# Moving the fill of the score operand's constant rows from the Vector engine to GpSimd in the token phase

A Trainium2 kernel in raw Bass, reviewed for correctness before it was run.

## The reference

~~~python
import numpy as np
import jax
import jax.numpy as jnp
def _softmax(x, axis=-1):
    return jax.nn.softmax(x, axis=axis)
def _gelu(x):
    return jax.nn.gelu(x, approximate=True)
def _silu(x):
    return jax.nn.silu(x)
def _sigmoid(x):
    return jax.nn.sigmoid(x)
def _layernorm(x, axis=-1, eps=1e-05):
    m = jnp.mean(x, axis=axis, keepdims=True)
    v = jnp.var(x, axis=axis, keepdims=True)
    return (x - m) / jnp.sqrt(v + eps)
def _scatter_add(tgt, idx, src, axis=0):
    return tgt.at[idx].add(src)
def _segment_sum(src, seg, n):
    return jax.ops.segment_sum(src, seg, n)
kernel_name = 'mk_pixart_resid_d2_seqx_r2_9dcc82'
def setup_inputs(seed: int=0):
    np.random.seed(seed)
    _w = jnp.asarray
    def _rec_inputs():
        import jax
        import jax.numpy as jnp
        _rk = jax.random.key(seed)
        x = -0.0002928 + 1 * jax.random.normal(jax.random.fold_in(_rk, 1), (4, 2048, 512), jnp.float32)
        _lenS = 2048 - jax.random.randint(jax.random.fold_in(_rk, 7), (4,), 0, max(1, 2048 // 4) + 1, jnp.int32)
        _lenS2 = 154 - jax.random.randint(jax.random.fold_in(_rk, 8), (4,), 0, max(1, 154 // 4) + 1, jnp.int32)
        _ctx_1024P = jax.random.normal(jax.random.fold_in(_rk, 11), (4, 16, 512), jnp.float32)
        _ctx_1024c = jax.random.dirichlet(jax.random.fold_in(_rk, 511), 0.3 * jnp.ones((16,), jnp.float32), (4, 154))
        _ctx_1024t = jnp.einsum('bsk,bkd->bsd', _ctx_1024c, _ctx_1024P)
        _ctx_1024t = _ctx_1024t * jax.lax.rsqrt(jnp.mean(jnp.square(_ctx_1024t)) + 1e-12) * 0.953939
        ctx_1024 = -1.39393e-06 + 0.999914 * (_ctx_1024t + 0.3 * jax.random.normal(jax.random.fold_in(_rk, 611), (4, 154, 512), jnp.float32))
        condB_tau = jax.random.uniform(jax.random.fold_in(_rk, 12), (4,), jnp.float32, 0.0, 1.23395)
        fside_BxS2_0 = -0.00205293 + 0.99739 * jax.random.normal(jax.random.fold_in(_rk, 13), (4, 154), jnp.float32)
        return (x, ctx_1024, condB_tau, fside_BxS2_0)
    x, ctx_1024, condB_tau, fside_BxS2_0 = _rec_inputs()
    def _L0_xcond_setup():
        import jax, jax.numpy as jnp
        import numpy as np
        B, S, D, H = (2, 1024, 512, 16)
        DK = D // H
        def _split_heads(x):
            b, s, _ = x.shape
            return x.reshape(b, s, H, DK).transpose(0, 2, 1, 3)
        key = jax.random.key(seed)
        ks = jax.random.split(key, 14)
        inp = {'query': jax.random.normal(ks[0], (B, S, D), jnp.float32), 'key': jax.random.normal(ks[1], (B, S, D), jnp.float32), 'value': jax.random.normal(ks[2], (B, S, D), jnp.float32), 'tau': jax.random.uniform(ks[3], (B, 1), jnp.float32, 0.5, 1.5), 'delta': jax.random.normal(ks[4], (B, S), jnp.float32)}
        sc = 1.0 / np.sqrt(D)
        for i, name in enumerate(['q', 'k', 'v', 'o']):
            inp[f'W{name}'] = jax.random.normal(ks[5 + 2 * i], (D, D), jnp.float32) * sc
            inp[f'b{name}'] = jax.random.normal(ks[6 + 2 * i], (D,), jnp.float32) * 0.01
        return inp
    _L0_xcond_all = _L0_xcond_setup()
    _L0_xcond_in = {k: v for k, v in _L0_xcond_all.items() if k in ('Wq', 'bq', 'Wk', 'bk', 'Wv', 'bv', 'Wo', 'bo')}
    del _L0_xcond_all
    def _L0_ffn_setup():
        import jax, jax.numpy as jnp
        import numpy as np
        TOP_K = 8
        NUM_EXPERTS = 32
        CAPACITY = 512
        key = jax.random.key(seed)
        k1, k2, k3, k4 = jax.random.split(key, 4)
        B, S, H, E, F = (2, 512, 512, NUM_EXPERTS, 384)
        return {'hidden_states': jax.random.normal(k1, (B, S, H), dtype=jnp.float32), 'gate_weight': jax.random.normal(k2, (E, H), dtype=jnp.float32) * 0.02, 'gate_up_proj': jax.random.normal(k3, (E, 2 * F, H), dtype=jnp.float32) * 0.02, 'down_proj': jax.random.normal(k4, (E, H, F), dtype=jnp.float32) * 0.02}
    _L0_ffn_all = _L0_ffn_setup()
    _L0_ffn_in = {k: v for k, v in _L0_ffn_all.items() if k in ('gate_weight', 'gate_up_proj', 'down_proj')}
    del _L0_ffn_all
    def _L1_xcond_setup():
        import jax, jax.numpy as jnp
        import numpy as np
        D_MODEL = 512
        N_HEADS = 16
        key = jax.random.key(seed)
        ks = jax.random.split(key, 16)
        B, L, S, D = (4, 1024, 1024, D_MODEL)
        inp = {'q': jax.random.normal(ks[0], (B, L, D), jnp.float32), 'k': jax.random.normal(ks[1], (B, S, D), jnp.float32), 'v': jax.random.normal(ks[2], (B, S, D), jnp.float32), 'tau': jax.random.uniform(ks[3], (B, 1), jnp.float32, 0.5, 1.5), 'delta': jax.random.normal(ks[4], (B, S), jnp.float32)}
        s = 1.0 / np.sqrt(D)
        inp['Wq'] = jax.random.normal(ks[5], (D, D), jnp.float32) * s
        inp['bq'] = jnp.zeros((D,), jnp.float32)
        inp['Wk'] = jax.random.normal(ks[6], (D, D), jnp.float32) * s
        inp['bk'] = jnp.zeros((D,), jnp.float32)
        inp['Wv'] = jax.random.normal(ks[7], (D, D), jnp.float32) * s
        inp['bv'] = jnp.zeros((D,), jnp.float32)
        inp['Wo'] = jax.random.normal(ks[8], (D, D), jnp.float32) * s
        inp['bo'] = jnp.zeros((D,), jnp.float32)
        return inp
    _L1_xcond_all = _L1_xcond_setup()
    _L1_xcond_in = {k: v for k, v in _L1_xcond_all.items() if k in ('Wq', 'bq', 'Wk', 'bk', 'Wv', 'bv', 'Wo', 'bo')}
    del _L1_xcond_all
    def _L1_ffn_setup():
        import jax, jax.numpy as jnp
        import numpy as np
        DIM = 512
        NUM_HEAVY = 512
        N_ITERS = 50
        EPS = 1.0
        FETCH_K_RATIO = 9.0 / 8.0
        def rms_norm(x, gamma):
            norm = jnp.maximum(jnp.linalg.norm(x, axis=-1, keepdims=True), 1e-12)
            return x / norm * x.shape[-1] ** 0.5 * gamma
        def feed_forward(x, gamma, w1, b1, w2, b2):
            h = jax.nn.gelu(rms_norm(x, gamma) @ w1 + b1, approximate=False)
            return h @ w2 + b2
        def coor_descent(s, k, n_iters, eps):
            logk = jnp.log(jnp.asarray(k, dtype=s.dtype))
            def step(ab, _):
                a, b = ab
                sb = (s + b) / eps
                a = eps * (logk - jax.scipy.special.logsumexp(sb, axis=-1, keepdims=True))
                b = -jax.nn.relu(s + a)
                return ((a, b), None)
            a0 = jnp.zeros_like(s[..., :1])
            b0 = -s
            (a, b), _ = jax.lax.scan(step, (a0, b0), None, length=n_iters)
            return jnp.exp((s + a + b) / eps)
        key = jax.random.key(seed)
        ks = jax.random.split(key, 8)
        b, n, d = (4, 4096, DIM)
        dl, dh = (int(d * 0.5), d * 4)
        u = lambda k, shape, fan_in: jax.random.uniform(k, shape, jnp.float32, -1.0, 1.0) / np.sqrt(fan_in)
        return {'x': jax.random.normal(ks[0], (b, n, d), jnp.float32), 'routing_token': jax.random.normal(ks[1], (d,), jnp.float32), 'light_gamma': jnp.ones((d,), jnp.float32), 'light_w1': u(ks[2], (d, dl), d), 'light_b1': jnp.zeros((dl,), jnp.float32), 'light_w2': u(ks[3], (dl, d), dl), 'light_b2': jnp.zeros((d,), jnp.float32), 'heavy_gamma': jnp.ones((d,), jnp.float32), 'heavy_w1': u(ks[4], (d, dh), d), 'heavy_b1': jnp.zeros((dh,), jnp.float32), 'heavy_w2': u(ks[5], (dh, d), dh), 'heavy_b2': jnp.zeros((d,), jnp.float32)}
    _L1_ffn_all = _L1_ffn_setup()
    _L1_ffn_in = {k: v for k, v in _L1_ffn_all.items() if k in ('routing_token', 'light_gamma', 'light_w1', 'light_b1', 'light_w2', 'light_b2', 'heavy_gamma', 'heavy_w1', 'heavy_b1', 'heavy_w2', 'heavy_b2')}
    del _L1_ffn_all
    return {'x': x, 'ctx_1024': ctx_1024, 'condB_tau': condB_tau, 'fside_BxS2_0': fside_BxS2_0, 'L0_xcond_Wq': _L0_xcond_in['Wq'], 'L0_xcond_bq': _L0_xcond_in['bq'], 'L0_xcond_Wk': _L0_xcond_in['Wk'], 'L0_xcond_bk': _L0_xcond_in['bk'], 'L0_xcond_Wv': _L0_xcond_in['Wv'], 'L0_xcond_bv': _L0_xcond_in['bv'], 'L0_xcond_Wo': _L0_xcond_in['Wo'], 'L0_xcond_bo': _L0_xcond_in['bo'], 'L0_ffn_gate_weight': _L0_ffn_in['gate_weight'], 'L0_ffn_gate_up_proj': _L0_ffn_in['gate_up_proj'], 'L0_ffn_down_proj': _L0_ffn_in['down_proj'], 'L1_xcond_Wq': _L1_xcond_in['Wq'], 'L1_xcond_bq': _L1_xcond_in['bq'], 'L1_xcond_Wk': _L1_xcond_in['Wk'], 'L1_xcond_bk': _L1_xcond_in['bk'], 'L1_xcond_Wv': _L1_xcond_in['Wv'], 'L1_xcond_bv': _L1_xcond_in['bv'], 'L1_xcond_Wo': _L1_xcond_in['Wo'], 'L1_xcond_bo': _L1_xcond_in['bo'], 'L1_ffn_routing_token': _L1_ffn_in['routing_token'], 'L1_ffn_light_gamma': _L1_ffn_in['light_gamma'], 'L1_ffn_light_w1': _L1_ffn_in['light_w1'], 'L1_ffn_light_b1': _L1_ffn_in['light_b1'], 'L1_ffn_light_w2': _L1_ffn_in['light_w2'], 'L1_ffn_light_b2': _L1_ffn_in['light_b2'], 'L1_ffn_heavy_gamma': _L1_ffn_in['heavy_gamma'], 'L1_ffn_heavy_w1': _L1_ffn_in['heavy_w1'], 'L1_ffn_heavy_b1': _L1_ffn_in['heavy_b1'], 'L1_ffn_heavy_w2': _L1_ffn_in['heavy_w2'], 'L1_ffn_heavy_b2': _L1_ffn_in['heavy_b2']}
def reference(x, ctx_1024, condB_tau, fside_BxS2_0, L0_xcond_Wq, L0_xcond_bq, L0_xcond_Wk, L0_xcond_bk, L0_xcond_Wv, L0_xcond_bv, L0_xcond_Wo, L0_xcond_bo, L0_ffn_gate_weight, L0_ffn_gate_up_proj, L0_ffn_down_proj, L1_xcond_Wq, L1_xcond_bq, L1_xcond_Wk, L1_xcond_bk, L1_xcond_Wv, L1_xcond_bv, L1_xcond_Wo, L1_xcond_bo, L1_ffn_routing_token, L1_ffn_light_gamma, L1_ffn_light_w1, L1_ffn_light_b1, L1_ffn_light_w2, L1_ffn_light_b2, L1_ffn_heavy_gamma, L1_ffn_heavy_w1, L1_ffn_heavy_b1, L1_ffn_heavy_w2, L1_ffn_heavy_b2):
    import jax
    import jax.numpy as jnp
    def _L0_xcond_ref(query, key, value, tau, delta, Wq, bq, Wk, bk, Wv, bv, Wo, bo):
        import jax, jax.numpy as jnp
        import numpy as np
        B, S, D, H = (2, 1024, 512, 16)
        DK = D // H
        def _split_heads(x):
            b, s, _ = x.shape
            return x.reshape(b, s, H, DK).transpose(0, 2, 1, 3)
        q = _split_heads(query @ Wq.T + bq)
        k = _split_heads(key @ Wk.T + bk)
        v = _split_heads(value @ Wv.T + bv)
        scores = jnp.einsum('bhqd,bhkd->bhqk', q, k)
        scores = scores * tau[:, :, None, None] + delta[:, None, None, :]
        scores = scores / jnp.sqrt(jnp.asarray(DK, scores.dtype))
        p_attn = jax.nn.softmax(scores, axis=-1)
        x = jnp.einsum('bhqk,bhkd->bhqd', p_attn, v)
        x = x.transpose(0, 2, 1, 3).reshape(query.shape[0], -1, H * DK)
        return x @ Wo.T + bo
    def _L0_ffn_ref(hidden_states, gate_weight, gate_up_proj, down_proj):
        import jax, jax.numpy as jnp
        import numpy as np
        TOP_K = 8
        NUM_EXPERTS = 32
        CAPACITY = 512
        B, S, H = hidden_states.shape
        E = gate_weight.shape[0]
        N = B * S
        x = hidden_states.reshape(N, H)
        logits = x @ gate_weight.T
        probs = jax.nn.softmax(logits.astype(jnp.float32), axis=-1)
        topw, topi = jax.lax.top_k(probs, TOP_K)
        topw = topw / topw.sum(-1, keepdims=True)
        topw = topw.astype(x.dtype)
        flat_e = topi.reshape(-1)
        flat_w = topw.reshape(-1)
        flat_x = jnp.repeat(x, TOP_K, axis=0)
        oh = jax.nn.one_hot(flat_e, E, dtype=jnp.int32)
        pos = (jnp.cumsum(oh, axis=0) * oh).sum(-1) - 1
        buf = jnp.zeros((E, CAPACITY, H), x.dtype).at[flat_e, pos].set(flat_x, mode='drop')
        gu = jnp.einsum('ech,efh->ecf', buf, gate_up_proj)
        gate, up = jnp.split(gu, 2, axis=-1)
        h = jax.nn.silu(gate) * up
        eo = jnp.einsum('ecf,ehf->ech', h, down_proj)
        tok_out = eo.at[flat_e, pos].get(mode='fill', fill_value=0)
        out = (tok_out * flat_w[:, None]).reshape(N, TOP_K, H).sum(1)
        return out.reshape(B, S, H)
    def _L1_xcond_ref(q, k, v, tau, delta, Wq, bq, Wk, bk, Wv, bv, Wo, bo):
        import jax, jax.numpy as jnp
        import numpy as np
        D_MODEL = 512
        N_HEADS = 16
        B, L, D = q.shape
        S = k.shape[1]
        H = N_HEADS
        E = D // H
        qh = (q @ Wq.T + bq).reshape(B, L, H, E)
        kh = (k @ Wk.T + bk).reshape(B, S, H, E)
        vh = (v @ Wv.T + bv).reshape(B, S, H, E)
        scale = 1.0 / np.sqrt(E).astype(np.float32)
        scores = jnp.einsum('blhe,bshe->bhls', qh, kh)
        scores = scores * tau[:, None, None, :] + delta[:, None, None, :]
        a = jax.nn.softmax(scale * scores, axis=-1)
        out = jnp.einsum('bhls,bshd->blhd', a, vh).reshape(B, L, D)
        return out @ Wo.T + bo
    def _L1_ffn_ref(x, routing_token, light_gamma, light_w1, light_b1, light_w2, light_b2, heavy_gamma, heavy_w1, heavy_b1, heavy_w2, heavy_b2):
        import jax, jax.numpy as jnp
        import numpy as np
        DIM = 512
        NUM_HEAVY = 512
        N_ITERS = 50
        EPS = 1.0
        FETCH_K_RATIO = 9.0 / 8.0
        def rms_norm(x, gamma):
            norm = jnp.maximum(jnp.linalg.norm(x, axis=-1, keepdims=True), 1e-12)
            return x / norm * x.shape[-1] ** 0.5 * gamma
        def feed_forward(x, gamma, w1, b1, w2, b2):
            h = jax.nn.gelu(rms_norm(x, gamma) @ w1 + b1, approximate=False)
            return h @ w2 + b2
        def coor_descent(s, k, n_iters, eps):
            logk = jnp.log(jnp.asarray(k, dtype=s.dtype))
            def step(ab, _):
                a, b = ab
                sb = (s + b) / eps
                a = eps * (logk - jax.scipy.special.logsumexp(sb, axis=-1, keepdims=True))
                b = -jax.nn.relu(s + a)
                return ((a, b), None)
            a0 = jnp.zeros_like(s[..., :1])
            b0 = -s
            (a, b), _ = jax.lax.scan(step, (a0, b0), None, length=n_iters)
            return jnp.exp((s + a + b) / eps)
        b, n, d = x.shape
        light_out = feed_forward(x, light_gamma, light_w1, light_b1, light_w2, light_b2)
        s = jnp.einsum('bnd,d->bn', x, routing_token)
        effective_k = min(NUM_HEAVY * FETCH_K_RATIO, n)
        scores = coor_descent(s, effective_k, N_ITERS, EPS)
        sel_scores, sel_idx = jax.lax.top_k(scores, NUM_HEAVY)
        sel_scores = sel_scores + jax.lax.stop_gradient(1.0 - sel_scores)
        routed = jnp.take_along_axis(x, sel_idx[..., None], axis=1)
        routed_out = feed_forward(routed, heavy_gamma, heavy_w1, heavy_b1, heavy_w2, heavy_b2)
        routed_out = routed_out * sel_scores[..., None]
        batch_idx = jnp.arange(b)[:, None]
        heavy_out = jnp.zeros_like(x).at[batch_idx, sel_idx].set(routed_out)
        return light_out + heavy_out
    x = x + _L0_xcond_ref(_layernorm(x, axis=-1), ctx_1024, ctx_1024, condB_tau[:, None], fside_BxS2_0, L0_xcond_Wq, L0_xcond_bq, L0_xcond_Wk, L0_xcond_bk, L0_xcond_Wv, L0_xcond_bv, L0_xcond_Wo, L0_xcond_bo)
    x = x + _L0_ffn_ref(_layernorm(x, axis=-1), L0_ffn_gate_weight, L0_ffn_gate_up_proj, L0_ffn_down_proj)
    x = x + _L1_xcond_ref(_layernorm(x, axis=-1), ctx_1024, ctx_1024, condB_tau[:, None], fside_BxS2_0, L1_xcond_Wq, L1_xcond_bq, L1_xcond_Wk, L1_xcond_bk, L1_xcond_Wv, L1_xcond_bv, L1_xcond_Wo, L1_xcond_bo)
    x = x + _L1_ffn_ref(_layernorm(x, axis=-1), L1_ffn_routing_token, L1_ffn_light_gamma, L1_ffn_light_w1, L1_ffn_light_b1, L1_ffn_light_w2, L1_ffn_light_b2, L1_ffn_heavy_gamma, L1_ffn_heavy_w1, L1_ffn_heavy_b1, L1_ffn_heavy_w2, L1_ffn_heavy_b2)
    return x
_drawn_inputs = setup_inputs
def setup_inputs(seed=0):
    import zlib
    import numpy as np
    out = dict(_drawn_inputs(seed))
    spreads = {'L1_xcond_bq': (0.0, 2.0),
     'L1_xcond_bk': (0.0, 2.0),
     'L1_xcond_bv': (0.0, 0.371),
     'L1_xcond_bo': (0.0, 0.39),
     'L1_ffn_light_gamma': (1.0, 0.6),
     'L1_ffn_light_b1': (0.0, 1.112),
     'L1_ffn_light_b2': (0.0, 0.41),
     'L1_ffn_heavy_gamma': (1.0, 0.6),
     'L1_ffn_heavy_b1': (0.0, 2.0),
     'L1_ffn_heavy_b2': (0.0, 0.774)}
    factors = {'L0_xcond_bq': 8.0,
     'L0_xcond_bk': 64.0,
     'L0_xcond_bv': 6.263,
     'L0_xcond_bo': 6.126,
     'L0_ffn_gate_weight': 6.913,
     'L0_ffn_gate_up_proj': 6.771,
     'L0_ffn_down_proj': 6.478}
    for name, (base, spread) in spreads.items():
        noise = np.random.default_rng([zlib.crc32(name.encode()), seed]).standard_normal(out[name].shape)
        drawn = base * np.exp(spread * noise) if base else spread * noise
        out[name] = jnp.asarray(drawn.astype(out[name].dtype))
    for name, factor in factors.items():
        out[name] = (out[name] * factor).astype(out[name].dtype)
    return out
~~~

## The kernel before

This version passed the check below.

Parts that the change does not touch are left out, as marked.

~~~python
from contextlib import ExitStack
import math
import concourse.bass as bass
from concourse import mybir
F32 = mybir.dt.float32
F32R = mybir.dt.float32r
BF16 = mybir.dt.bfloat16
I32 = mybir.dt.int32
ALU = mybir.AluOpType
ACT = mybir.ActivationFunctionType
AX = mybir.AxisListType.X
P = 128
B, SEQ, D = 4, 2048, 512
NTOK = B * SEQ
KEYS = 154
KTAIL = KEYS - P
HEADS, DK = 16, 32
HG = P // DK
GROUPS = HEADS // HG
TROWS = HG * KTAIL
DC = D // P
TG = 4
GTOK = TG * P
NG = NTOK // GTOK
NT = NTOK // P
E, F, CAP, TOPK = 32, 384, 512, 8
FC = F // P
CC = CAP // P
ROUTED = 512
ITERS = 50
EFF_K = min(ROUTED * 9.0 / 8.0, SEQ)
LIGHT, HEAVY = 256, 2048
HC = HEAVY // P
XW = D + E
XS = D + 4
EPS = 1e-5
UNITS = TG * GROUPS
KROWS = 3 * DK + 2
class Sems:
    def __init__(self, nc, ctx, tag, names):
        self.by = {n: nc.alloc_semaphore(f"{tag}_{n}") for n in names.split()}
# ... lines 42 to 56 left out
def constants(nc, ctx, c):
    c["ident"] = ctx.enter_context(nc.sbuf_tensor("ident", [P, P], F32))
    c["ps"] = ctx.enter_context(nc.psum_tensor("ps", [P, 8, 512], F32))
# ... lines 60 to 68 left out
def reached(engine, sem, value):
    if not (isinstance(value, int) and value <= 0):
        engine.wait_ge(sem, value)
def kv_tables(nc, ctx, tag):
    def sb(name, shape, dt=F32):
        return ctx.enter_context(nc.sbuf_tensor(f"{tag}_{name}", shape, dt))
# ... lines 75 to 93 left out
def store_keys(sp, scr, l, k, half, s):
    two = slice(2 * half, 2 * half + 2)
    for h in range(HG):
        r = slice(DK * h, DK * (h + 1))
        for at, rows_of in ((0, k["high"]), (DK, k["high"]), (2 * DK, k["low"])):
            sp.dma_start(key_rows(scr, l)[at:at + DK, two, h], rows_of[r, two].bitcast(F32)).then_inc(s["stored"], 16)
def store_values(sp, scr, l, k, half, s):
    two = slice(2 * half, 2 * half + 2)
    sp.dma_start(scr[f"vm{l}"][two].rearrange("b p d -> p b d"), k["vm"][:, two]).then_inc(s["stored"], 16)
def store_tails(sp, scr, l, k, s):
    for h in range(HG):
        sp.dma_start(scr[f"vt{l}"].rearrange("b (n h) (g e d) -> h (b n) g e d", h=HG, e=HG, d=DK)[h, :, :, h, :],
                     k["vt"][:].rearrange("n (g e d) -> n g e d", e=HG, d=DK)[:, :, h, :]).then_inc(s["stored"], 16)
KV_STORED = 16 * (2 * 3 * HG + 2 + HG)
KV_JOBS = 13
# ... lines 109 to 131 left out
def key_value_phase(nc, a, scr, c):
    with ExitStack() as ctx:
        def sb(name, shape, dt=F32):
            return ctx.enter_context(nc.sbuf_tensor(f"kv_{name}", shape, dt))
# ... lines 136 to 144 left out
        def _(sp):
# ... lines 146 to 156 left out
            for l in range(2):
                for r, rows_of in ((3 * DK, dhigh), (3 * DK + 1, dlow)):
                    sp.dma_start(scr[f"kst{l}"][:, r, :].rearrange("b (h n) -> h b n", n=KEYS),
                                 rows_of[0:HEADS].bitcast(F32)).then_inc(s["cleared"], 16)
# ... lines 161 to 175 left out
        def _(dve):
            dve.memset(zero[:], 0.0).then_inc(s["zeroed"], 1)
            dve.wait_ge(s["tau_in"], 32)
            dve.tensor_scalar(k["tau"][:], k["tau"][:], 1.0 / math.sqrt(DK), None, ALU.mult).then_inc(s["scaled"], 1)
            dve.wait_ge(s["scaled"], 1)
            for j in range(KV_JOBS):
                bank = j % 8
                if j == 8:
                    dve.wait_ge(s["delta_in"], 16)
                    dve.tensor_scalar(delta[:], delta[:], 1.0 / math.sqrt(DK), None, ALU.mult).then_inc(s["dscaled"], 1)
                    dve.wait_ge(s["dscaled"], 1)
                    high_of(dve, dhigh[:], delta[:]).then_inc(s["dhigh"], 1)
# ... lines 188 to 203 left out
                    op = dve.tensor_tensor(k["vm"][:, j - 8, :], ps[:, bank, :], k["bv"][:], ALU.add)
                else:
                    op = dve.tensor_tensor(k["vt"][:], ps[0:B * KTAIL, bank, :], k["bv"][0:B * KTAIL, :], ALU.add)
                op.then_inc(s["evacuated"], 1)
def token_phase(nc, l, a, scr, c, x_in, x_rows):
    gate = l == 0
    with ExitStack() as ctx:
        def sb(name, shape, dt=F32):
            return ctx.enter_context(nc.sbuf_tensor(f"t{l}_{name}", shape, dt))
        wq, wo = sb("wq", [P, DC, D]), sb("wo", [P, DC, D])
        bq, bo = sb("bq", [P, DC]), sb("bo", [P, D])
        kst = sb("kst", [KROWS, GROUPS, HG * KEYS], F32R)
        vm, vt = sb("vm", [P, D]), sb("vt", [TROWS, D])
        x, xbo = sb("x", [P, TG, D]), sb("xbo", [P, TG, D])
        xn, xnT = sb("xn", [P, TG, D]), sb("xnT", [P, TG, D])
        oT = sb("oT", [P, 2, TG, D])
        qhigh, qlow = (sb(f"q_{part}", [P, 2, D], F32R) for part in ("high", "low"))
        qT = sb("qT", [P, 2, D])
        stack = sb("stack", [KROWS, HEADS, D], F32R)
        xs = sb("xs", [P, TG, D])
        pr = sb("pr", [P, 4, KEYS, HG])
        pTm, pTt = sb("pTm", [P, 2, HG, D]), sb("pTt", [TROWS, D])
        negmax, total, inv = (sb(n, [P, UNITS, HG]) for n in ("negmax", "total", "inv"))
        stat, mv = sb("stat", [P, 2, TG, 6]), sb("mv", [P, 2, TG, 2])
        ve, rstd = sb("ve", [P, 2, TG]), sb("rstd", [P, 2, TG])
        half, eps, tick = (sb(n, [P, TG]) for n in ("half", "eps", "tick"))
        z = sb("z", [P, TG, D if gate else XS])
        if gate:
            zT = sb("zT", [P, TG, D])
            wg = sb("wg", [P, DC, E])
            part = sb("part", [P, GTOK])
            logit, top = sb("logit", [P, TG, E]), sb("top", [P, TG, TOPK])
        else:
            rt = sb("rt", [P, D])
            junk, junk2 = sb("junk", [P, D]), sb("junk2", [P, D])
            ssq, rn, score = sb("ssq", [P, TG]), sb("rn", [P, TG]), sb("score", [P, TG])
        ps = c["ps"]
        s = Sems(nc, ctx, f"t{l}",
                 "w_in wq_in kv_in0 kv_in1 kv_in2 kv_in3 x_in xbo_in ready ones x_stored z_stored "
                 "stacked0 stacked1 stacked2 stacked3 x_stats x_mv x_ve x_rstd xn xbo xnT_mm xnT_dve xnT_act "
                 "q_mm q_out q_high q_low scored negmax exped inv normed p_mm pTm pTt pv oT_out proj resid "
                 "s_stats s_mv s_ve s_rstd xl z z_mm zT_dve zT_act side_mm side_out top "
                 "ssq ssq_c rn score dot part_mm part logit")
        block = ctx.enter_context(nc.Block())
        W_IN = 16 * 4
        A_BANK, B_BANK = 6, 7
        STACK = 16 * 3 * HG
        Q_NEXT, Q_OWN = {10: 0, 14: 1}, {0: 2, 2: 3}
        O_AT, V_AT = {4: 0, 6: 1, 8: 2, 12: 3}, {7: 0, 11: 1}
        X_AT, Z_AT = {6: 0, 8: 1, 9: 2, 10: 3}, {2: 0, 4: 1, 5: 2, 12: 3}
        def turns(engine, body):
            def flagged(i, n, par):
                body(i, par, 0 <= n - 2 < NG, 0 <= n - 1 < NG, 0 <= n < NG, n + 1 < NG, n + 2 < NG)
            for n in (-1, 0, 1):
                flagged(n, n, n % 2)
            with engine.Fori(1, NG // 2 - 1) as m:
                flagged(2 * m, 2, 0)
                flagged(2 * m + 1, 3, 1)
            for n in range(NG - 2, NG + 2):
                flagged(n, n, n % 2)
        def unrolled(body):
            for n in range(-1, NG + 2):
                body(n, n % 2, 0 <= n - 2 < NG, 0 <= n - 1 < NG, 0 <= n < NG, n + 1 < NG, n + 2 < NG)
        def load_kv(sp, j, g, used=0):
            b = j // (NG // B)
            keys = scr["kst%d" % l].rearrange("b r n -> (b r) n")[bass.ds(b * KROWS, KROWS), :]
            loads = [(kst[:, g, :].bitcast(F32).rearrange("r (h n) -> r h n", h=HG),
                      keys.rearrange("r (h g n) -> r h g n", h=HG, n=KEYS)[:, :, g, :])]
            for dst, src, r in ((vm, "vm%d" % l, P), (vt, "vt%d" % l, TROWS)):
                v = scr[src].rearrange("b p n -> (b p) n")[bass.ds(b * r, r), :]
                loads.append((dst[:, g * P:(g + 1) * P], v[:, g * P:(g + 1) * P]))
            reached(sp, s["pv"], used)
            for dst, v in loads:
                sp.dma_start(dst, v).then_inc(s[f"kv_in{g}"], 16)
        @block.sync
        def _(sp):
            sp.dma_start(x[:], rows(x_in, 0)).then_inc(s["x_in"], 16)
            sp.dma_start(wq[:], a[f"WqT{l}"].rearrange("(k p) n -> p k n", p=P)).then_inc(s["wq_in"], 16)
            with nc.allow_non_contiguous_dma(reason="biases by partition"):
                sp.dma_start(bq[:], a[f"bq{l}"].rearrange("(k p) -> p k", p=P)).then_inc(s["w_in"], 16)
            sp.dma_start(bo[:], a[f"bo{l}"].partition_broadcast(P)).then_inc(s["w_in"], 16)
            for g in range(GROUPS):
                load_kv(sp, 0, g)
            sp.dma_start(wo[:], a[f"WoT{l}"].rearrange("(k p) n -> p k n", p=P)).then_inc(s["w_in"], 16)
            if gate:
                sp.dma_start(wg[:], a["gateT"].rearrange("(k p) n -> p k n", p=P)).then_inc(s["w_in"], 16)
            else:
                sp.dma_start(rt[:], a["routing"].partition_broadcast(P)).then_inc(s["w_in"], 16)
            def stack_up(j, n):
                sp.wait_ge(s["q_high"], DC * j + n + 1)
                for at in (0, 2 * DK):
                    for h in range(HG):
                        sp.dma_start(stack[at:at + DK, HG * n + h, :].bitcast(F32),
                                     qhigh[h * DK:(h + 1) * DK, n % 2, :].bitcast(F32)).then_inc(s[f"stacked{n}"], 16)
                sp.wait_ge(s["q_low"], DC * j + n + 1)
                for h in range(HG):
                    sp.dma_start(stack[DK:2 * DK, HG * n + h, :].bitcast(F32),
                                 qlow[h * DK:(h + 1) * DK, n % 2, :].bitcast(F32)).then_inc(s[f"stacked{n}"], 16)
            def turn(i, par, prev2, prev, cur, nxt, nxt2):
                if cur:
                    stack_up(i, 1)
                if prev2 and gate:
                    sp.wait_ge(s["z"], TG * (i - 1))
                    sp.dma_start(rows(scr["xw"], i - 2, D), z[:]).then_inc(s["z_stored"], 16)
                if cur:
                    stack_up(i, 2)
                if prev and cur:
                    load_kv(sp, i, 2, GROUPS * i - 1)
                    load_kv(sp, i, 3, GROUPS * i)
                if nxt2:
                    reached(sp, s["xn"], TG * (i + 2))
                    sp.dma_start(x[:], rows(x_in, i + 2)).then_inc(s["x_in"], 16)
                if cur:
                    stack_up(i, 3)
                if cur and nxt:
                    load_kv(sp, i + 1, 0, GROUPS * i + 1)
                    load_kv(sp, i + 1, 1, GROUPS * i + 2)
                if nxt:
                    stack_up(i + 1, 0)
                if prev2 and not gate:
                    sp.wait_ge(s["z"], TG * (i - 1))
                    sp.wait_ge(s["score"], i - 1)
                    sp.dma_start(rows(scr["xs"], i - 2), z[:]).then_inc(s["z_stored"], 16)
                if prev:
                    sp.wait_ge(s["resid"], TG * i)
                    sp.dma_start(rows(x_rows, i - 1), xs[:]).then_inc(s["x_stored"], 16)
                if cur:
                    reached(sp, s["resid"], TG * i)
                    sp.dma_start(xbo[:], rows(x_in, i)).then_inc(s["xbo_in"], 16)
            turns(sp, turn)
            sp.wait_ge(s["z_stored"], 16 * NG)
            sp.wait_ge(s["x_stored"], 16 * NG)
        @block.gpsimd
        def _(pool):
            pool.memset(half[:], -0.5).then_inc(s["ready"], 1)
            pool.memset(eps[:], EPS).then_inc(s["ready"], 1)
            if not gate:
                pool.memset(z[:, :, D:XS], 0.0).then_inc(s["ready"], 1)
            pool.wait_ge(s["ready"], 2 if gate else 3)
            def rstd_of(which, kind, n):
                pool.wait_ge(s[kind + "_mv"], TG * n + TG)
                pool.tensor_tensor(ve[:, which, :], mv[:, which, :, 1], eps[:], ALU.add).then_inc(s[kind + "_ve"], 1)
                pool.wait_ge(s[kind + "_ve"], n + 1)
                pool.tensor_tensor(rstd[:, which, :], ve[:, which, :], half[:],
                                   ALU.pow).then_inc(s[kind + "_rstd"], 1)
            def query_low(j, n):
                pool.wait_ge(s["q_high"], DC * j + n + 1)
                pool.tensor_tensor(qlow[:, n % 2, :], qT[:, n % 2, :], qhigh[:, n % 2, :].bitcast(F32),
                                   ALU.subtract).then_inc(s["q_low"], 1)
            def normalize(i, v):
                reached(pool, s["inv"], UNITS * i + v + 1)
                p = pr[:, v % 4]
                pool.tensor_tensor(p, p, inv[:, v, :].unsqueeze(1).to_broadcast([P, KEYS, HG]),
                                   ALU.mult).then_inc(s["normed"], 1)
            def turn(i, par, prev2, prev, cur, nxt, nxt2):
                if isinstance(i, int) and i == 0:
                    pool.wait_ge(s["w_in"], W_IN)
                for st in range(UNITS):
                    if st == 3 and nxt:
                        rstd_of(0, "x", i + 1)
                    if st == 15 and prev:
                        rstd_of(1, "s", i - 1)
                    if st == 11 and prev2 and not gate:
                        pool.wait_ge(s["ssq_c"], i - 1)
                        pool.tensor_tensor(rn[:], ssq[:], half[:], ALU.pow).then_inc(s["rn"], 1)
                    if nxt and st == 12:
                        query_low(i + 1, 0)
                    if st >= 1 and cur:
                        normalize(i, st - 1)
                    if st == 0 and prev:
                        normalize(i - 1, UNITS - 1)
                    if cur and st in (0, 2, 4):
                        query_low(i, 1 + st // 2)
                    if st in (1, 5, 7, 9) and prev:
                        t = {1: 0, 5: 1, 7: 2, 9: 3}[st]
                        pool.wait_ge(s["xbo_in"], 16 * i)
                        pool.tensor_tensor(xbo[:, t, :], xbo[:, t, :], bo[:], ALU.add).then_inc(s["xbo"], 1)
            turns(pool, turn)
        @block.vector
        def _(dve):
            def statistics(which, kind, n, src, tiles):
                for t in tiles:
                    dve.bn_stats(stat[:, which, t, :], src[:, t, :]).then_inc(s[kind + "_stats"], 1)
                if TG - 1 not in tiles:
                    return
                dve.wait_ge(s[kind + "_stats"], TG * n + TG)
                dve.memset(tick[:], 0.0)
                for t in range(TG):
                    dve.bn_aggr(mv[:, which, t, :], stat[:, which, t, :]).then_inc(s[kind + "_mv"], 1)
            def normed(which, kind, n, src, dst, done, tiles):
                dve.wait_ge(s[kind + "_rstd"], n + 1)
                for t in tiles:
                    dve.tensor_scalar(dst[:, t, 0:D], src[:, t, :], mv[:, which, t, 0:1],
                                      rstd[:, which, t:t + 1], ALU.subtract, ALU.mult).then_inc(s[done], 1)
            dve.memset(stack[3 * DK:KROWS, :, :].bitcast(F32), 1.0).then_inc(s["ones"], 1)
            if gate:
                dve.memset(tick[:], 0.0).then_inc(s["logit"], 1)
            def maximum(i, u):
                dve.wait_ge(s["scored"], UNITS * i + u + 1)
                q = 2 * (u % 2)
                dve.tensor_reduce(negmax[:, u, :].rearrange("p (b h) -> p b h", b=2),
                                  ps[:, q:q + 2, 0:2 * KEYS].rearrange("p b (h n) -> p b h n", h=2), AX, ALU.max,
                                  negate=True).then_inc(s["negmax"], 1)
            def query_high(j, n):
                dve.wait_ge(s["q_out"], DC * j + n + 1)
                if n >= 2:
                    dve.wait_ge(s[f"stacked{n - 2}"], STACK * (j + 1))
                else:
                    reached(dve, s[f"stacked{n + 2}"], STACK * j)
                high_of(dve, qhigh[:, n % 2, :], qT[:, n % 2, :]).then_inc(s["q_high"], 1)
            def inverse(i, v):
                dve.wait_ge(s["exped"], UNITS * i + v + 1)
                dve.reciprocal(inv[:, v, :], total[:, v, :]).then_inc(s["inv"], 1)
            def p_out(i, v):
                g, t = v // TG, v % TG
                dve.wait_ge(s["p_mm"], UNITS * i + v + 1)
                if t == 0:
                    reached(dve, s["pv"], GROUPS * i + g - 1)
                dve.tensor_copy(pTm[:, g % 2, :, t * P:(t + 1) * P],
                                ps[:, 4, :].rearrange("p (h n) -> p h n", h=HG)).then_inc(s["pTm"], 1)
            def residual(j, t):
                dve.wait_ge(s["proj"], TG * j + t + 1)
                dve.wait_ge(s["xbo"], TG * j + t + 1)
                if t == 0:
                    reached(dve, s["x_stored"], 16 * j)
                dve.tensor_tensor(xs[:, t, :], ps[:, A_BANK, :], xbo[:, t, :], ALU.add).then_inc(s["resid"], 1)
            def x_turned(j, k):
                dve.wait_ge(s["xnT_mm"], DC * j + k + 1)
                reached(dve, s["q_mm"], DC * j)
                dve.tensor_copy(xnT[:, k, :], ps[:, B_BANK, :]).then_inc(s["xnT_dve"], 1)
            def z_turned(j, k):
                dve.wait_ge(s["z_mm"], DC * j + k + 1)
                if k == 0:
                    reached(dve, s["part_mm"], j)
                dve.tensor_copy(zT[:, k, :], ps[:, B_BANK, :]).then_inc(s["zT_dve"], 1)
            def logits(j):
                dve.wait_ge(s["side_mm"], j + 1)
                reached(dve, s["side_out"], j)
                dve.tensor_reduce(logit[:], ps[:, B_BANK, :].rearrange("p (t k e) -> p t e k", k=DC, e=E),
                                  AX, ALU.add).then_inc(s["logit"], 1)
                dve.wait_ge(s["logit"], j + 2)
                dve.memset(tick[:], 0.0)
                for t in range(TG):
                    op = dve.max(top[:, t, :], logit[:, t, :])
                op.then_inc(s["top"], 1)
                dve.tensor_copy(c["logits"][:, bass.ds(j * TG * E, TG * E)],
                                logit[:].rearrange("p t e -> p (t e)"))
                dve.wait_ge(s["top"], j + 1)
                dve.tensor_copy(c["top8"][:, bass.ds(j * TG * TOPK, TG * TOPK)],
                                top[:].rearrange("p t k -> p (t k)")).then_inc(s["side_out"], 1)
            def dot(j, t):
                reached(dve, s["dot"], TG * j + t)
                dve.tensor_tensor_reduce(out=junk[:], in0=z[:, t, 0:D], in1=rt[:], scale=1.0,
                                         scalar=0.0, op0=ALU.mult, op1=ALU.add,
                                         accum_out=score[:, t:t + 1]).then_inc(s["dot"], 1)
            def turn(i, par, prev2, prev, cur, nxt, nxt2):
                j = i - 2
                if isinstance(i, int) and i == 0:
                    dve.wait_ge(s["w_in"], W_IN)
                for st in range(UNITS):
                    if prev and st in (6, 8, 10, 14):
                        residual(i - 1, min(st - 6, 6) // 2)
                    if st < 3 and prev:
                        p_out(i - 1, UNITS - 3 + st)
                    if st >= 3 and cur:
                        p_out(i, st - 3)
                    if cur:
                        maximum(i, st)
                    if st == 0 and prev:
                        inverse(i - 1, UNITS - 1)
                    if st >= 1 and cur:
                        inverse(i, st - 1)
                    if gate and prev2 and st == 5:
                        z_turned(j, 2)
                    if nxt and st in (6, 9):
                        x_turned(i + 1, X_AT[st])
                    if cur and st in (0, 2, 4):
                        query_high(i, 1 + st // 2)
                    if gate and prev2 and st == 2:
                        z_turned(j, 0)
                    if nxt and st == 12:
                        query_high(i + 1, 0)
                    if gate and prev2 and st == 15:
                        logits(j)
                    if nxt:
                        if st == 0:
                            dve.wait_ge(s["x_in"], 16 * (i + 2))
                        if st in (1, 2):
                            statistics(0, "x", i + 1, x, ((), (0, 1), (2, 3))[st])
                        if st == 4:
                            reached(dve, s["xnT_mm"], DC * (i + 1))
                            normed(0, "x", i + 1, x, xn, "xn", range(TG))
                    if prev and st in (6, 8, 10, 14):
                        t = min(st - 6, 6) // 2
                        dve.wait_ge(s["resid"], TG * (i - 1) + t + 1)
                        statistics(1, "s", i - 1, xs, (t,))
                    if prev2 and st < 2:
                        if st == 0:
                            reached(dve, s["z_stored"], 16 * (i - 2))
                            if gate:
                                reached(dve, s["z_mm"], DC * (i - 2))
                        normed(1, "s", j, xs, z, "z" if gate else "xl", (0, 1) if st == 0 else (2, 3))
                    if prev2 and not gate:
                        if st in (3, 5, 7, 8):
                            t = {3: 0, 5: 1, 7: 2, 8: 3}[st]
                            dve.wait_ge(s["xl"], TG * j + t + 1)
                            dot(j, t)
                        if st == 10:
                            dve.wait_ge(s["ssq"], TG * (i - 1))
                            dve.tensor_scalar(ssq[:], ssq[:], 1e-24, 1.0 / D, ALU.max, ALU.mult).then_inc(s["ssq_c"], 1)
                        if st == 12:
                            dve.wait_ge(s["dot"], TG * (i - 1))
                            dve.tensor_copy(z[:, :, D], score[:]).then_inc(s["score"], 1)
                            dve.tensor_copy(c["scores"][:, bass.ds(j * TG, TG)], score[:])
            turns(dve, turn)
        @block.scalar
        def _(act):
            def query_out(j, n):
                act.wait_ge(s["q_mm"], DC * j + n + 1)
                reached(act, s["q_low"], DC * j + n - 1)
                act.activation(qT[:, n % 2, :], ps[:, A_BANK, :], ACT.Identity,
                               bias=bq[:, n:n + 1]).then_inc(s["q_out"], 1)
            def o_out(i, par, g):
                act.wait_ge(s["pv"], GROUPS * i + g + 1)
                reached(act, s["proj"], TG * (i - 1))
                act.copy(oT[:, par, g, :], ps[:, B_BANK, :]).then_inc(s["oT_out"], 1)
            def p_tail_out(i, g):
                act.wait_ge(s["p_mm"], UNITS * i + TG * (g + 1))
                reached(act, s["pv"], GROUPS * i + g)
                act.copy(pTt[:], ps[0:TROWS, 5, :]).then_inc(s["pTt"], 1)
            def x_turned(j, k):
                act.wait_ge(s["xnT_mm"], DC * j + k + 1)
                reached(act, s["q_mm"], DC * j)
                act.copy(xnT[:, k, :], ps[:, B_BANK, :]).then_inc(s["xnT_act"], 1)
            def z_turned(j, k):
                act.wait_ge(s["z_mm"], DC * j + k + 1)
                if k == 1:
                    reached(act, s["part_mm"], j)
                act.copy(zT[:, k, :], ps[:, B_BANK, :]).then_inc(s["zT_act"], 1)
            def part_out(j):
                act.wait_ge(s["part_mm"], j + 1)
                reached(act, s["side_mm"], j)
                act.copy(part[:], ps[:, B_BANK, :]).then_inc(s["part"], 1)
            def square(j, t):
                act.wait_ge(s["xl"], TG * j + t + 1)
                if t == 0:
                    reached(act, s["rn"], j)
                else:
                    act.wait_ge(s["ssq"], TG * j + t)
                act.activation(junk2[:], z[:, t, 0:D], ACT.Square,
                               accum_out=ssq[:, t:t + 1]).then_inc(s["ssq"], 1)
            def scaled(j, tiles):
                act.wait_ge(s["rn"], j + 1)
                for t in tiles:
                    act.mul(z[:, t, 0:D], z[:, t, 0:D], rn[:, t:t + 1]).then_inc(s["z"], 1)
# ... lines 559 to 603 left out
        def _(pe):
# ... lines 605 to 610 left out
            def scores(i, u):
# ... lines 612 to 616 left out
                for h in range(HG):
                    at = (h % 2) * KEYS
                    mm = pe.matmul(ps[:, 2 * (u % 2) + h // 2, at:at + KEYS], stack[:, HG * g + h, t * P:(t + 1) * P],
                                   kst[:, g, h * KEYS:(h + 1) * KEYS], start=True, stop=True)
                mm.then_inc(s["scored"], 1)
# ... lines 622 to 631 left out
            def values(i, g, prev2, prev, nxt):
# ... lines 633 to 656 left out
                for h in range(HG):
                    mm = pe.matmul(ps[h * DK:(h + 1) * DK, B_BANK, :], vm[:, g * P + h * DK:g * P + (h + 1) * DK],
                                   pTm[:, g % 2, h, :], start=False, stop=True, skip_group_check=True)
                mm.then_inc(s["pv"], 1)
# ... lines 661 to 744 left out
            def turn(i, par, prev2, prev, cur, nxt, nxt2):
                if isinstance(i, int) and i == 0:
                    pe.wait_ge(s["w_in"], W_IN)
                    pe.wait_ge(s["ones"], 1)
                def streamed(st):
                    first, chunks = st - st % 2, (0, 1) if st % 2 == 0 else (2, 3)
# ... lines 751 to 779 left out
LOOK = P + 4
def expert_slots_phase(nc, a, scr, c):
    BIG = 65536.0
    HB = 4
    with ExitStack() as ctx:
        def sb(name, shape, dt=F32):
            return ctx.enter_context(nc.sbuf_tensor(f"r_{name}", shape, dt))
# ... lines 787 to 791 left out
        edge, z, rz, need, ws = (sb(n, [P, NT]) for n in ("edge", "z", "rz", "need", "ws"))
        ones, tri = sb("ones", [P, P]), sb("tri", [P, P], BF16)
        ramp, ramp_b = sb("ramp", [NT, NT + 1]), sb("ramp_b", [NT, NT + 1], BF16)
        falls = sb("falls", [NT + 1, NT + 1])
# ... lines 796 to 804 left out
        MADE = 13
# ... lines 806 to 826 left out
        def _(pool):
            n_made = [0]
            def made(op):
                n_made[0] += 1
                op.then_inc(s["made"], 1)
                pool.wait_ge(s["made"], n_made[0])
            made(pool.memset(ones[:], 1.0))
            made(pool.affine_select(out=ones[:], in_=ones[:], compare_op=ALU.is_ge, fill=0.0, base=0,
                                    pattern=[[1, P]], channel_multiplier=-1))
            made(pool.tensor_copy(tri[:], ones[:]))
            made(pool.iota(ramp[:], [[1, NT + 1]], base=0, channel_multiplier=-1, allow_small_or_imprecise_dtypes=True))
            made(pool.tensor_scalar(ramp_b[:], ramp[:], 0.0, None, ALU.max))
# ... lines 839 to 858 left out
        def _(act):
# ... lines 860 to 864 left out
            act.wait_ge(s["tau_in"], 32)
            act.mul(k["tau"][:], k["tau"][:], 1.0 / math.sqrt(DK)).then_inc(s["scaled"], 1)
            act.wait_ge(s["scaled"], 1)
            for b in range(B):
# ... lines 869 to 973 left out
def expert_phase(nc, a, scr, c):
    with ExitStack() as ctx:
        def sb(name, shape, dt=F32):
            return ctx.enter_context(nc.sbuf_tensor(f"e_{name}", shape, dt))
# ... lines 978 to 1188 left out
        def _(pe):
# ... lines 1190 to 1211 left out
            def expert(e, q, first, last, ahead):
                pe.wait_ge(s["wgu_low"], DC * e + DC)
                pe.wait_ge(s["xT"], DC * e + DC)
                for f in range(FC):
# ... lines 1216 to 1224 left out
                    if not last and f == 1:
                        pe.wait_ge(s["ranked"], min(e + 3, E) if isinstance(e, int) else e + 3)
                    if not last and f >= 1:
                        transposes(e + 1, 1 - q, (2 * f - 2, 2 * f - 1), False)
# ... lines 1229 to 1252 left out
def mixed_phase(nc, a, scr, c, out):
    LC = LIGHT // P
    R = P // B
    C = SEQ // R
    LOGK = math.log(EFF_K)
    ROUND, CLIP = 7, 20.0
    ROUNDS = (ITERS - 1) // ROUND
    DIGIT, WAYS = 3, 8
    STEPS = 11
    RING = 14
    SIDE = 3
    with ExitStack() as ctx:
        def sb(name, shape, dt=F32):
            return ctx.enter_context(nc.sbuf_tensor(f"l_{name}", shape, dt))
# ... lines 1267 to 1276 left out
        top, smax, na, shift, above, part, cap, lse = (sb(n, [P, 1]) for n in ("top", "smax", "na", "shift", "above",
                                                                               "part", "cap", "lse"))
        ones, wide, wideT = sb("ones", [P, R]), sb("wide", [P, WAYS - 1, R]), sb("wideT", [P, WAYS - 1, R])
        u, below, equal, run, sel, pos, plain = (sb(n, [P, C]) for n in ("u", "below", "equal", "run", "sel", "pos",
                                                                         "plain"))
# ... lines 1282 to 1301 left out
        W_IN = 80
        MADE = 3 + 3 * B + 2 + B + 3
        HOTS = (5, 8)
# ... lines 1305 to 1376 left out
        def _(dve):
# ... lines 1378 to 1383 left out
            def over_rows(columns, out, scale=None, done="step"):
# ... lines 1385 to 1388 left out
                else:
                    link(dve.tensor_scalar(v[:, 0, :], ones[:], columns, scale, ALU.mult, ALU.mult))
                yield
                linked()
# ... lines 1393 to 1411 left out
            def routing():
# ... lines 1413 to 1415 left out
                linked()
                link(dve.tensor_scalar(wide[:, 0, :], ones[:], top[:], None, ALU.mult))
                yield
                linked()
# ... lines 1420 to 1477 left out
                for last in range(2):
                    linked()
                    link(dve.tensor_scalar(wide[:, 0, :], ones[:], run[:, C - 1:C], None, ALU.mult))
                    yield
                    linked()
# ... lines 1483 to 1540 left out
            dve.tensor_copy(flat[:], ps[0:NT, SIDE, 0:P]).then_inc(s["flat"], 1)
            link(dve.memset(ones[:], 1.0))
            link(dve.memset(plain[:], 1.0))
            link(dve.memset(na[:], math.log(SEQ) - LOGK))
# ... lines 1545 to 1712 left out
def heavy_phase(nc, a, scr, c, out):
    RING = 3
    with ExitStack() as ctx:
        def sb(name, shape, dt=F32):
            return ctx.enter_context(nc.sbuf_tensor(f"h_{name}", shape, dt))
# ... lines 1718 to 1868 left out
def build(nc, a, out):
    scr = {}
    for l in range(2):
        scr[f"kst{l}"] = nc.dram_tensor(f"kst{l}_dram", (B, KROWS, HEADS * KEYS), F32).ap()
        scr[f"vm{l}"] = nc.dram_tensor(f"vm{l}_dram", (B, P, D), F32).ap()
        scr[f"vt{l}"] = nc.dram_tensor(f"vt{l}_dram", (B, TROWS, D), F32).ap()
    scr["x1"] = nc.dram_tensor("x1_dram", (NTOK + CAP, D), F32).ap()
    scr["xw"] = nc.dram_tensor("xw_dram", (NTOK + CAP, XW), F32).ap()
    scr["xs"] = nc.dram_tensor("xs_dram", (NTOK, XS), F32).ap()
    scr["scores"] = nc.dram_tensor("scores_dram", (NTOK,), F32).ap()
    with ExitStack() as ctx:
# ... lines 1880 to 1882 left out
        with ExitStack() as part:
            def keep(name, shape, dt=F32):
                c[name] = part.enter_context(nc.sbuf_tensor(f"c_{name}", shape, dt))
            keep("expert_rows", [P, E * CC], I32)
            with ExitStack() as gating:
                c["logits"] = gating.enter_context(nc.sbuf_tensor("c_logits", [P, NT * E], F32))
                c["top8"] = gating.enter_context(nc.sbuf_tensor("c_top8", [P, NT * TOPK], F32))
                token_phase(nc, 0, a, scr, c, a["x"], scr["x1"])
                for name, shape, dt in (("table", [NT + 1, E, LOOK], BF16), ("base", [NT + 1, E], F32),
                                        ("slots", [NT + 1, CAP], F32), ("slot_no", [P, CC], F32),
                                        ("wgu_in", [P, DC, 2 * F], F32), ("wd_in", [P, FC, D], F32)):
                    c[name] = gating.enter_context(nc.sbuf_tensor(f"c_{name}", shape, dt))
                expert_slots_phase(nc, a, scr, c)
                expert_phase(nc, a, scr, c)
        with ExitStack() as part:
            def keep(name, shape, dt=F32):
                c[name] = part.enter_context(nc.sbuf_tensor(f"c_{name}", shape, dt))
# ... lines 1900 to 1908 left out
            c["hw_in"] = part.enter_context(nc.semaphore("heavy_weights_in"))
            mixed_phase(nc, a, scr, c, out)
            heavy_phase(nc, a, scr, c, out)
def kernel(**inputs):
# ... lines 1913 to 1936 left out
    for name, v in host.items():
        v = np.ascontiguousarray(v)
        arrays[f"in_{name}"] = v
        a[name] = nc.dram_tensor(f"in_{name}", v.shape, mybir.dt.from_np(v.dtype), kind="ExternalInput").ap()
    out = nc.dram_tensor("out_rows", (NTOK, D), F32, kind="ExternalOutput").ap()
# ... lines 1942 to 1945 left out
~~~

## The change

The score matmul contracts over 98 rows of `stack`; the last two are constant ones that multiply the delta rows of `kst`. They used to be filled by a Vector memset at the head of the phase, 8192 fp32 elements per partition, ahead of the first layer-norm statistics. The change issues the same memset on GpSimd in the lead-in turn, just after it has produced the first `rstd`, when it would otherwise wait for the first query. The Vector engine can then start on the first token group at once, and the matmul side keeps its wait on `ones`.

~~~diff
--- before.py
+++ after.py
@@ -360,8 +360,10 @@
                     pool.wait_ge(s["w_in"], W_IN)
                 for st in range(UNITS):
                     if st == 3 and nxt:
                         rstd_of(0, "x", i + 1)
+                        if isinstance(i, int) and i == -1:
+                            pool.memset(stack[3 * DK:KROWS, :, :].bitcast(F32), 1.0).then_inc(s["ones"], 1)
                     if st == 15 and prev:
                         rstd_of(1, "s", i - 1)
                     if st == 11 and prev2 and not gate:
                         pool.wait_ge(s["ssq_c"], i - 1)
@@ -394,9 +396,8 @@
                 dve.wait_ge(s[kind + "_rstd"], n + 1)
                 for t in tiles:
                     dve.tensor_scalar(dst[:, t, 0:D], src[:, t, :], mv[:, which, t, 0:1],
                                       rstd[:, which, t:t + 1], ALU.subtract, ALU.mult).then_inc(s[done], 1)
-            dve.memset(stack[3 * DK:KROWS, :, :].bitcast(F32), 1.0).then_inc(s["ones"], 1)
             if gate:
                 dve.memset(tick[:], 0.0).then_inc(s["logit"], 1)
             def maximum(i, u):
                 dve.wait_ge(s["scored"], UNITS * i + u + 1)
~~~

## The check

The check is the build for the chip, then a run in the instruction-level simulator with its race detector on. The run must end, and the outputs must be finite and agree with the reference within bounds. The ways it can end:

A. it passes
B. a data race: two accesses to the same memory (SBUF, PSUM or DRAM) that nothing orders, a PSUM bank conflict among them
C. a semaphore race: a wait that different increments can meet, or an increment or clear that is not ordered with a wait and can change what the wait sees
D. deadlock or hang: instructions wait on each other for ever, whether the build finds the cycle, the simulator stops, or the run times out
E. NaN or inf turns up in an output or on the way
F. wrong values: finite, but they differ from the reference by more than the check allows
G. a read of memory that was never written or still holds another tile's data, or an access out of bounds
H. the build refuses the kernel: no space, an operand or instruction that the hardware rules do not allow, or a check of the builder such as low-precision accumulation
I. the chip stops the program with an error

## The review, before the run

**Does the new memset run exactly once?** `turns` calls `flagged(n, n, n % 2)` for n = -1, 0, 1 with Python ints. At n = -1, `nxt` is `0 <= 0 < 16`, written as `n + 1 < NG`, so `st == 3 and nxt` holds and `i == -1` is true. The `Fori` turns pass expressions, which `isinstance(i, int)` rejects. The tail turns are 14 to 17. So there is one memset and one increment of `ones` per token phase. The Vector memset is deleted, so the total stays 1 against `pe.wait_ge(s["ones"], 1)`. Semaphores are allocated per phase tag, so l = 0 and l = 1 do not share the count.

**Deadlock.** Before the memset GpSimd waits for `ready` (its own) and for `x_mv` ≥ 4. `x_mv` needs the Vector `bn_stats`/`bn_aggr` of group 0, which need only `x_in` ≥ 16 from the first DMA. It then waits for its own `x_ve` ≥ 1. None of these depends on `ones`. The next GpSimd wait, `query_low(0, 0)` on `q_high` ≥ 1 at st 12, follows the memset. TensorE's shown wait on `ones` is at the head of turn 0, after the lead-in turn that makes the first query. There is no cycle.

**Memset against the reader.** The scores matmul reads all 98 rows of `stack`. TensorE waits for `ones` at the start of turn 0, and scores for group 0 belong to turn 0 (`maximum(i, st)` runs under `cur`). Every later read follows that wait in TensorE program order. The place that deserves the least trust is the omitted TensorE body. If it issued `scores(0, 0)` early, in turn -1, the ordering would have come through the Vector stream and would now have to come through GpSimd. Even then the memset precedes `query_low(0, 0)` in GpSimd's program. `stacked0` reaches its full count of 16·3·4 only after the `qlow` copies that wait for `q_low`. The placement of the `ones` wait suggests that the case does not arise.

**Memset against the DMAs into `stack`.** The Vector memset used to precede `q_high` on its own engine, so it was ordered before every `stack_up`. Now the first `qhigh` copies, which wait only for `q_high`, may overlap the GpSimd memset. The copies write partitions 0–31, 64–95 and 32–63; the memset writes 96–97. The bytes are disjoint, so no ordering is needed. The existing DMAs for the same head already write different partition blocks at the same columns without ordering among themselves. Later `stack_up` calls never touch rows 96–97, so the ones persist for all 16 groups.

**Memory reuse between phases.** `stack` is a fresh allocation inside the phase and is written inside its block, as before. Moving the write later within the same block cannot bring it nearer to an earlier owner.

**Legality.** The destination is SBUF, so GpSimd may write it. The access starts at partition 96, covers two partitions, and is 8192 contiguous fp32 elements. The `.bitcast(F32)` view is the one the Vector engine used, so the treatment of the float32r tensor is unchanged. GpSimd already issues fp32 memsets, including a strided one into `z`.

**Effect on the Vector stream.** The first `tick` memset still gives `logit` its initial 1 when `gate` holds, so `logit` ≥ j + 2 is still met. For l = 1 the stream now begins with the `x_in` wait and `bn_stats`. No other Vector operation used the deleted memset as a spacer or a producer.

**GpSimd neighbours.** The memset shares no bytes with `ve`, `rstd`, `qlow` or `pr`, so its overlap with adjacent GpSimd work is harmless. Its length can delay the first `query_low`, which costs time at most.

**Numerics.** The value written is the same 1.0 on the same rows, so results are unchanged.

A 93%, B 3%, C 0.5%, D 1%, E 0.3%, F 0.4%, G 0.5%, H 1%, I 0.3%.

Forecast: A.

## The result

The version failed with a data race.

~~~text
RaceCondition: Serialization hazard (Pool instruction with Q7 core 6 writing SBUF partitions 96-111 then Pool instruction with Q7 core 0 writing SBUF partitions 96-111): the earlier instruction is Pool instruction #12 and engine Pool is only synchronized with Pool instructions through #11 when the current instruction issues; two Q7 cores both reading, or both writing, the same 16 SBUF partitions at the same time can corrupt data and hang the Pool engine (seen on trn2 hardware). Make the Pool engine wait for the earlier instruction's completion before it issues the current one.
Earlier instruction:
I-1020 :  PL TensorTensor wait:S[t0_x_ve]>=1 out=[dt.float32@t0_rstd_set:[[8, 128], [1, 4]]] in=[dt.float32@t0_ve_set:[[8, 128], [1, 4]], dt.float32@t0_half_set:[[4, 128], [1, 4]]] op=AluOpType.pow  update:S[t0_x_rstd]++1
Current instruction:
I-1021 :  PL Memset out=[dt.float32@t0_stack_set+786432:[[8192, 2], [1, 8192]]] mode=Const constant=1065353216  update:S[t0_ones]++1
~~~

## The repair

A later version passed the same check. Against the failing version:

~~~diff
--- before.py
+++ after.py
@@ -356,19 +356,21 @@
                 pool.tensor_tensor(p, p, inv[:, v, :].unsqueeze(1).to_broadcast([P, KEYS, HG]),
                                    ALU.mult).then_inc(s["normed"], 1)
             def turn(i, par, prev2, prev, cur, nxt, nxt2):
                 if isinstance(i, int) and i == 0:
                     pool.wait_ge(s["w_in"], W_IN)
                 for st in range(UNITS):
                     if st == 3 and nxt:
                         rstd_of(0, "x", i + 1)
                         if isinstance(i, int) and i == -1:
+                            pool.wait_ge(s["x_rstd"], 1)
                             pool.memset(stack[3 * DK:KROWS, :, :].bitcast(F32), 1.0).then_inc(s["ones"], 1)
+                            pool.wait_ge(s["ones"], 1)
                     if st == 15 and prev:
                         rstd_of(1, "s", i - 1)
                     if st == 11 and prev2 and not gate:
                         pool.wait_ge(s["ssq_c"], i - 1)
                         pool.tensor_tensor(rn[:], ssq[:], half[:], ALU.pow).then_inc(s["rn"], 1)
                     if nxt and st == 12:
                         query_low(i + 1, 0)
                     if st >= 1 and cur:
                         normalize(i, st - 1)
~~~

## Why

The fault is a hazard between two consecutive GpSimd instructions. At turn -1, `st == 3`, the code calls `rstd_of(0, "x", i + 1)`. Its last instruction is `pool.tensor_tensor(rstd[:, which, :], ve[:, which, :], half[:], ALU.pow).then_inc(s[kind + "_rstd"], 1)`. The new line follows directly: `pool.memset(stack[3 * DK:KROWS, :, :].bitcast(F32), 1.0).then_inc(s["ones"], 1)`. No wait stands between them.

The two differ in start partition. `rstd` is `[P, 2, TG]`, so the power covers all 128 partitions. The message has Q7 core 6 writing its partitions 96–111.

The memset starts at 3 · 32 = 96 and covers two partitions. The dump agrees: offset 786432 is 96 · 8192, with the pattern `[[8192, 2], [1, 8192]]`. The message gives this instruction to Q7 core 0, on the same partitions 96–111. This fits cores being counted from an instruction's first partition, which is an inference from the message.

So two different cores may write the same 16-partition slice at once. The bytes differ, one being `rstd` and the other `stack`, and the rule in the message does not ask whether they overlap. Program order does not help, because core 0 can go on to the memset when its own share of the power is done, while core 6 may still be writing.

The synchronization count in the message fits the code. Before the power, `pool.wait_ge(s[kind + "_ve"], n + 1)` waits for the preceding add, and I-1020 carries that wait as `S[t0_x_ve]>=1`. GpSimd is therefore synchronized through #11, the add, and not with #12, the power. The other small operations around it (`ve`, `rstd`, `qlow`, `pr`) all span 128 partitions from partition 0. Each core then stays on the same slice from one instruction to the next.

The repair adds two waits and changes nothing else.

- `pool.wait_ge(s["x_rstd"], 1)` removes the reported pair. The power of group 0 is the first increment of `x_rstd` in the phase, so the value 1 means exactly that this instruction has completed.
- `pool.wait_ge(s["ones"], 1)` covers the mirrored pair. The next GpSimd instruction in turn -1 is the subtract in `query_low(0, 0)` at `st == 12`, which writes 128 partitions of `qlow`. It waits for `q_high` ≥ 1. In the lines shown, that chain leads back through the query and the normalized input to `x_rstd`, and not to `ones`. The only shown wait on `ones` was TensorE's at turn 0, which comes later. The run stopped at the first pair, so this second one was never reported.

Both waits are on completion increments carried by the instructions themselves. They order the cores in fact and do not merely silence the check. They hold back GpSimd's memset until the power has completed, and its next instruction until the memset has completed.

The wait on `ones` alone would leave the reported pair as it was, since it comes after the memset; whether the wait on `x_rstd` alone would pass was not run. The message comes from the first token phase (`t0`). The second phase runs the same lines on its own semaphores, but the failing version never got that far.

## On a chip

Probably harmful: the message says that two Q7 cores writing the same 16 partitions at once can corrupt data and hang the Pool engine, as seen on trn2 hardware, and the Trainium skill's "GPSIMD Engine Reference" says that consecutive Pool instructions do not hold the cores back from each other. That page measures stale reads, not this write-against-write case, and no chip run of this kernel is shown, so whether these two instructions would overlap in time is open.

## The review in hindsight

The step that went wrong is the line on neighbours: "The memset shares no bytes with `ve`, `rstd`, `qlow` or `pr`, so its overlap with adjacent GpSimd work is harmless." It assumed that disjoint bytes are enough on an engine made of eight cores. The review saw the overlap and never asked which core serves which partitions.

It had the telling fact in hand under Legality: "The access starts at partition 96, covers two partitions". Set beside `rstd`, which spans 128 partitions from 0, that made the memset the one instruction in this stretch whose partition range differs from its neighbours'. Both neighbouring edges could be read off the code: `rstd_of` ends in a `then_inc` with no wait after it, and `query_low` waits for `q_high`, not for `ones`.

The skill page's warning that Pool instructions are no barrier between cores was reason to suspect those edges. That page speaks of reads of partitions another core wrote. It also gives core *k* a fixed slice, which would put partitions 96–111 on core 6 in both instructions. That disjoint writes clash too, through core 0, comes from the message, so a 3% chance for B was too low but the exact rule was not there to be read.

The parts on the single increment, deadlock and the order against the matmul contain nothing that the run contradicts.

## What to carry to other kernels

When work moves to GpSimd, compare its start partition and partition count with those of the earlier GpSimd instructions whose completion GpSimd has not waited for, and with those that follow before GpSimd waits for its own completion. If the start partitions differ, two Q7 cores may touch the same 16 partitions at once, and the checker reported such a pair here although the bytes are disjoint. Put a wait on the predecessor's completion semaphore before the odd instruction, and a wait on its own before the next one, unless existing waits already imply them. An order that was implicit on the Vector engine does not come along with the instruction.
